# A change to a kernel

A Trainium2 kernel in raw Bass. Each change is traced through the code before it is run; then its result is given, and at the end why.

## The inputs

The reference program's inputs, by name, type and shape:

~~~text
x: float32 [64, 128, 128]
adj: float32 [64, 128, 128]
nodemask: float32 [64, 128]
L0_gnn_weight: float32 [5, 128, 128]
L0_gnn_w_ih: float32 [384, 128]
L0_gnn_w_hh: float32 [384, 128]
L0_gnn_b_ih: float32 [384]
L0_gnn_b_hh: float32 [384]
L1_gnn_W1: float32 [5, 128, 256]
L1_gnn_b1: float32 [5, 256]
L1_gnn_W2: float32 [5, 256, 128]
L1_gnn_b2: float32 [5, 128]
L1_gnn_fusion_w: float32 [5]
L2_gnn_W: float32 [128, 128]
L2_gnn_a: float32 [256, 1]
L2_gnn_gamma: float32 [128]
L2_gnn_beta: float32 [128]
L3_gnn_W_ioux: float32 [256, 128]
L3_gnn_b_ioux: float32 [256]
L3_gnn_W_iouh: float32 [256, 128]
L3_gnn_b_iouh: float32 [256]
L3_gnn_W_coux: float32 [128, 128]
L3_gnn_b_coux: float32 [128]
L3_gnn_W_couh: float32 [128, 128]
L3_gnn_b_couh: float32 [128]
~~~

## The kernel

This version passes the check below. Parts that the changes do not touch are left out, as marked.

~~~python
from contextlib import ExitStack
import concourse.bass as bass
from concourse import mybir
F32 = mybir.dt.float32
BF16 = mybir.dt.bfloat16
ALU = mybir.AluOpType
ACT = mybir.ActivationFunctionType
AX_X = mybir.AxisListType.X
P = 128
B = 64
LAYERS = 5
TILE = 4
COLS = TILE * P
PAIRS = B // (2 * TILE)
S = 8
SPAN = 32
BLOCK_PAIRS = [(k, target) for target in range(1, SPAN // S) for k in range(target)]
REACH = S + 3
FIRST_OF = [sum(REACH - 1 - k for k in range(s)) for s in range(S + 1)]
PARTS = (0, 64, 96)
EPS = 1e-5
ALPHA = 0.2
NEG = -9e15
GROUPS = (list(range(25)), list(range(9)), [0, *range(9, 15)], [6, 7, 8, 12, 13, 14], [3, 4, 5, 9, 10, 11])
JOINTS = 25
ROWS = [n for nodes in GROUPS for n in nodes]
Q = len(ROWS)
FIRST = [sum(len(nodes) for nodes in GROUPS[:g]) for g in range(len(GROUPS))]
HALVES = 2
T1 = 8
def runs(nodes):
    found, at = [], 0
    while at < len(nodes):
        k = 1
        while at + k < len(nodes) and nodes[at + k] == nodes[at] + k:
            k += 1
        found.append((at, nodes[at], k))
        at += k
    return found
def alone(eng, met):
    eng.wait_ge(met, 1)
def gated_convolution(nc, dram, X, adj, keep, consts, norm_t, root_diag, groups_ready, node_degree, degrees_ready):
    with nc.cleanup_on_exit(), ExitStack() as ctx:
        def sb(name, shape):
            return ctx.enter_context(nc.sbuf_tensor(name, shape, F32))
        def sem(name):
            return nc.alloc_semaphore(name)
# ... lines 48 to 78 left out
        ps = ctx.enter_context(nc.psum_tensor("ps0", [P, 8, COLS], F32))
        R, Z, HN, SHARED = (0, 1), (2, 3), (4, 5), (6, 7)
        BOTH = (7, 6, 5, 4, 3)
# ... lines 82 to 94 left out
        agg_copied = sem("agg_copied")
        r_done = sem("r_done")
        z_done = sem("z_done")
        n_done = sem("n_done")
        r_ready = sem("r_ready")
        z_ready = sem("z_ready")
        n_pre_ready = sem("n_pre_ready")
# ... lines 102 to 121 left out
        def graphs(it):
            return bass.ds(it * 2 * TILE, 2 * TILE)
        STEPS = 2 * LAYERS
        TURNED = STEPS - 2
        def first(it):
            return isinstance(it, int) and it == 0
        def last(it):
            return isinstance(it, int) and it == PAIRS - 1
        def pairs(eng, body):
            body(0)
            with eng.Fori(1, PAIRS - 1) as it:
                body(it)
            body(PAIRS - 1)
# ... lines 135 to 137 left out
            def adj_in(it, s, landed):
                part = bass.ds((it * 2 + s) * TILE, TILE)
                sp.dma_start(adj[:, part, :], dram["adj_nm"][:, part, :]).then_inc(landed[s], 16)
# ... lines 141 to 164 left out
        def _(act):
# ... lines 166 to 178 left out
            def take_back(it, s):
                act.wait_ge(turned, it * 2 + s + 1)
                nc.scalar.copy(back[:, s, :], ps[:, HN[s], :]).then_inc(back_ready, 1)
            def pair(it):
                for u in range(STEPS):
                    s, turn = u % 2, it * STEPS + u
                    act.wait_ge(agg_done, turn + 1)
                    nc.scalar.copy(agg_sb[:, s, :], ps[:, SHARED[1 - s], :]).then_inc(agg_copied, 1)
                    act.wait_ge(r_done, turn + 1)
                    nc.scalar.activation(r[:, s, :], ps[:, R[s], :], ACT.Sigmoid, bias=b_rz[:, 0:1]).then_inc(r_ready, 1)
                    act.wait_ge(z_done, turn + 1)
                    nc.scalar.activation(z[:, s, :], ps[:, Z[s], :], ACT.Sigmoid, bias=b_rz[:, 1:2]).then_inc(z_ready, 1)
                    if 0 < u < STEPS - 1:
                        act.wait_ge(rows_done, it * TURNED + u)
# ... lines 193 to 197 left out
                    act.wait_ge(n_pre_ready, turn + 1)
                    nc.scalar.activation(n[:, s, :], n_pre[:, s, :], ACT.Tanh, bias=b_ih[:, 2:3]).then_inc(n_ready, 1)
            pairs(act, pair)
            take_back(PAIRS - 1, 1)
        @block.gpsimd
        def _(pool):
# ... lines 204 to 224 left out
            def reciprocal_root(it, s):
                pool.wait_ge(moments_ready, it * 2 + s + 1)
                nc.gpsimd.tensor_tensor(mv[:, s, :, 1], mv[:, s, :, 1], consts["eps"][:, 0:TILE],
                                        ALU.add).then_inc(var_eps, 1)
                pool.wait_ge(var_eps, it * 2 + s + 1)
                nc.gpsimd.tensor_tensor(rstd[:, s, :], mv[:, s, :, 1], consts["minus_half"][:, 0:TILE],
                                        ALU.pow).then_inc(rstd_ready, 1)
            pool.wait_ge(const_ready, 1)
            def pair(it):
                for u in range(STEPS):
# ... lines 235 to 237 left out
                    pool.wait_ge(z_ready, turn + 1)
                    src = h_in if u < 2 else h
                    nc.gpsimd.tensor_tensor(zh[:, s, :], z[:, s, :], src[:, s, :], ALU.mult).then_inc(zh_ready, 1)
                    if u == 3:
# ... lines 242 to 271 left out
        def _(dve):
            def make_edges(it, s):
                if first(it):
                    dve.wait_ge(adj_first[s], 16)
                else:
                    dve.wait_ge(adj_loaded[s], it * 16)
                nc.vector.tensor_scalar(edges[:, s, :].rearrange("p (b n) -> p b n", b=TILE),
                                        adj[:, bass.ds((it * 2 + s) * TILE, TILE), :],
                                        0.0, None, ALU.not_equal).then_inc(edges_ready, 1)
# ... lines 281 to 300 left out
            def normalise(it, s):
                dve.wait_ge(rstd_ready, it * 2 + s + 1)
                for g in range(TILE):
                    b = it * 2 * TILE + s * TILE + g
                    one = nc.vector.tensor_scalar(X[:, bass.ds(b, 1), :], X[:, bass.ds(b, 1), :], mv[:, s, g, 0:1],
                                                  rstd[:, s, g:g + 1], ALU.subtract, ALU.mult)
                one.then_inc(normed, 1)
            def pair(it):
                for u in range(STEPS):
                    s, turn = u % 2, it * STEPS + u
                    if u < 2 and not first(it):
                        residual(it - 1, s)
                    dve.wait_ge(r_ready, turn + 1)
                    nc.vector.scalar_tensor_tensor(out=n_pre[:, s, :], in0=ps[:, HN[s], :], scalar=b_hh[:, 2:3],
                                                   in1=r[:, s, :], op0=ALU.add, op1=ALU.mult).then_inc(r_used, 1)
# ... lines 316 to 325 left out
                    dve.wait_ge(zh_ready, turn + 1)
                    dst = h_last if u >= STEPS - 2 else h
                    nc.vector.tensor_tensor(dst[:, s, :], n[:, s, :], zh[:, s, :], ALU.add).then_inc(h_ready, 1)
                    if u in (2, 3) and not first(it):
# ... lines 330 to 369 left out
        def _(pe):
# ... lines 371 to 380 left out
            def turn_back(it, s):
                pe.wait_ge(h_ready, it * STEPS + STEPS - 1 + s)
                for g in range(TILE):
                    one = nc.tensor.transpose(ps[:, HN[s], g * P:(g + 1) * P], h_last[:, s, g * P:(g + 1) * P],
                                              consts["identity"][:])
                one.then_inc(turned, 1)
            def hidden_n(state, s, half):
                cols = slice(half * COLS // 2, (half + 1) * COLS // 2)
                nc.tensor.matmul(ps[:, HN[s], cols], w_hh[:, 2, :], state[:, s, cols], start=True, stop=True)
            def pair(it):
                for u in range(STEPS):
                    s, layer, turn = u % 2, u // 2, it * STEPS + u
                    state, rows = (h_in, x_rows) if u < 2 else (h, h_rows)
                    if u < 2:
                        pe.wait_ge(h_loaded[s], (it + 1) * 16)
                        if not first(it):
                            pe.wait_ge(h_ready, turn - 1)
                    else:
                        pe.wait_ge(h_ready, turn - 1)
                        for g in range(TILE):
# ... lines 401 to 403 left out
                    if first(it) and u == 0:
                        pe.wait_ge(w_hh_in, 16)
                    nc.tensor.matmul(ps[:, R[s], :], w_hh[:, 0, :], state[:, s, :], start=True, stop=False)
                    if u < 2:
                        if first(it) and u == 0:
                            pe.wait_ge(both_ready, LAYERS)
                        nc.tensor.matmul(ps[:, Z[s], :], w_hh[:, 1, :], state[:, s, :], start=True, stop=False)
                        pe.wait_ge(rows_loaded[s], (it + 1) * 16)
                        pe.wait_ge(edges_ready, it * 2 + s + 1)
                    else:
                        hidden_n(state, s, 0)
                        pe.wait_ge(rows_copied, it * TURNED + u - 1)
# ... lines 416 to 421 left out
                    if u < 2:
                        if not first(it):
                            pe.wait_ge(back_ready, (it - 1) * 2 + s + 1)
                        hidden_n(state, s, 0)
                    else:
                        nc.tensor.matmul(ps[:, Z[s], :], w_hh[:, 1, :], state[:, s, :], start=True, stop=False)
                    hidden_n(state, s, 1)
                    pe.wait_ge(agg_copied, turn + 1)
                    nc.tensor.matmul(ps[:, R[s], :], w_both[:, layer, 0, :], agg_sb[:, s, :], start=False,
                                     stop=True).then_inc(r_done, 1)
                    nc.tensor.matmul(ps[:, SHARED[s], :], w_both[:, layer, 2, :], agg_sb[:, s, :], start=True,
                                     stop=True).then_inc(n_done, 1)
                    nc.tensor.matmul(ps[:, Z[s], :], w_both[:, layer, 1, :], agg_sb[:, s, :], start=False,
                                     stop=True).then_inc(z_done, 1)
                    if u == 0 and not first(it):
# ... lines 437 to 440 left out
def group_convolution(nc, dram, X, consts, norm_t, root_diag, groups_ready, node_degree, inverse_t, inverse_stored):
    with ExitStack() as ctx:
        def sb(name, shape):
            return ctx.enter_context(nc.sbuf_tensor(name, shape, F32))
        def sem(name):
            return ctx.enter_context(nc.semaphore(name))
        G, SLOTS = len(GROUPS), 4
        ROUNDS = B // T1 // SLOTS
# ... lines 449 to 468 left out
        ps = ctx.enter_context(nc.psum_tensor("ps1", [P, 8, 512], F32))
# ... lines 470 to 477 left out
        fuse_ready = sem("fuse_ready")
        x_ready = [sem(f"x_ready{s}") for s in range(SLOTS)]
        u_done = sem("u_done")
        u_ready = sem("u_ready")
# ... lines 482 to 504 left out
        def bank(k):
            return ps[:, k, 0:T1 * Q].rearrange("p (b q) -> p b q", b=T1)
        def group(ap, g):
            return ap[:, :, FIRST[g]:FIRST[g] + len(GROUPS[g])]
        RUNS = [(FIRST[g] + at, node, k) for g, nodes in enumerate(GROUPS) for at, node, k in runs(nodes)]
        PLACES = [[], []]
        for g in range(1, G):
            for at, node, k in runs(GROUPS[g]):
                free = all(node + k <= other or other + length <= node for _, other, length in PLACES[0])
                PLACES[0 if free else 1].append((FIRST[g] + at, node, k))
        def first(it, s):
            return it * SLOTS * T1 + s * T1
        block = ctx.enter_context(nc.Block())
        @block.sync
        def _(sp):
            sp.dma_start(w1[:], dram["L1_W1"]).then_inc(w_in, 16)
            sp.dma_start(w2[:], dram["L1_W2"]).then_inc(w_in, 16)
            sp.wait_ge(inverse_step, 5)
            sp.dma_start(inverse_t, turned[:]).then_inc(inverse_stored, 16)
            sp.dma_start(dram["inverse_n"], node_degree[:]).then_inc(inverse_stored, 16)
            with sp.Fori(0, ROUNDS) as it:
                for s in range(SLOTS):
                    sp.wait_ge(u_done, it * SLOTS + s + 1)
                    for q, node, k in RUNS:
                        sp.dma_start(x_in[q:q + k, s], X[node:node + k, bass.ds(first(it, s), T1), :]).then_inc(x_ready[s], 16)
            sp.wait_ge(inverse_stored, 32)
        @block.scalar
        def _(act):
# ... lines 533 to 538 left out
            with act.Fori(0, ROUNDS) as it:
# ... lines 540 to 542 left out
                for s in range(SLOTS):
                    act.wait_ge(hid_done, it * SLOTS + s + 1)
                    for g in range(G):
                        one = nc.scalar.activation(group(hid[:, s, 0], g), group(bank(2 * s), g), ACT.Relu,
                                                   bias=b1[:, g, 0:1])
                    one.then_inc(hid0_ready, 1)
                for s in range(SLOTS):
# ... lines 550 to 554 left out
                for s in range(SLOTS):
                    act.wait_ge(out_done, it * SLOTS + s + 1)
                    for g in range(G):
                        one = nc.scalar.activation(group(out_w[:, s], g), group(bank(2 * s), g), ACT.Relu,
                                                   bias=b2w[:, g:g + 1], scale=weight[:, g:g + 1])
                    one.then_inc(out_ready, 1)
        @block.gpsimd
        def _(pool):
            nc.gpsimd.memset(ones_q[:], 1.0).then_inc(ones_set, 1)
            with pool.Fori(0, ROUNDS) as it:
                for s in range(SLOTS):
                    pool.wait_ge(moments_ready, it * SLOTS + s + 1)
                    nc.gpsimd.tensor_tensor(mv[:, s, :, 1], mv[:, s, :, 1], consts["eps"][:, 0:T1],
                                            ALU.add).then_inc(var_eps, 1)
                    pool.wait_ge(var_eps, it * SLOTS + s + 1)
                    nc.gpsimd.tensor_tensor(rstd[:, s, :], mv[:, s, :, 1], consts["minus_half"][:, 0:T1],
                                            ALU.pow).then_inc(rstd_ready, 1)
# ... lines 572 to 641 left out
        def _(pe):
# ... lines 643 to 654 left out
            with pe.Fori(0, ROUNDS) as it:
                for s in range(SLOTS):
                    pe.wait_ge(x_ready[s], (it + 1) * 16 * len(RUNS))
                    pe.wait_ge(summed, it * SLOTS + s + 1)
                    for b in range(T1):
# ... lines 660 to 700 left out
def graph_attention(nc, dram, X, adj, keep, hn, consts):
    with ExitStack() as ctx:
        def sb(name, shape):
            return ctx.enter_context(nc.sbuf_tensor(name, shape, F32))
        def sem(name):
            return ctx.enter_context(nc.semaphore(name))
        SLOTS = 4
        ROUNDS = B // TILE // SLOTS
# ... lines 709 to 718 left out
        xt = sb("xt", [P, SLOTS, COLS])
        wh = sb("wh", [P, SLOTS, COLS])
        score = sb("score", [P, SLOTS, COLS])
        att = sb("att", [P, SLOTS, COLS])
# ... lines 723 to 728 left out
        ps = ctx.enter_context(nc.psum_tensor("ps2", [P, 8, COLS], F32))
# ... lines 730 to 759 left out
        def graph(ap, s, g):
            return ap[:, s, g * P:(g + 1) * P]
        def graphs(ap):
            return ap.rearrange("p (b d) -> p b d", b=TILE)
        block = ctx.enter_context(nc.Block())
        @block.sync
        def _(sp):
            with sp.Fori(0, ROUNDS) as it:
                for s in range(SLOTS):
                    tile = bass.ds((it * SLOTS + s) * TILE, TILE)
                    sp.wait_ge(x_turned, it * SLOTS + s + 1)
                    sp.dma_start(graphs(x_in[:, s]), X[:, tile, :]).then_inc(x_loaded[s], 16)
        @block.scalar
        def _(act):
# ... lines 774 to 778 left out
            with act.Fori(0, ROUNDS) as it:
                def turn(s):
                    return it * SLOTS + s + 1
# ... lines 782 to 787 left out
                for s in range(SLOTS):
                    act.wait_ge(top_ready, turn(s))
                    act.wait_ge(hn_ready, turn(s))
                    for g in range(TILE):
                        one = nc.scalar.activation(graph(att, s, g), graph(score, s, g), ACT.Exp,
                                                   bias=top[:, s, g:g + 1], accum_out=total[:, s, g:g + 1])
                    one.then_inc(exp_ready, 1)
                for s in range(SLOTS):
# ... lines 796 to 801 left out
        def _(pool):
            pool.sem_inc(hn_ready, SLOTS)
            with pool.Fori(0, ROUNDS) as it:
                def turn(s):
                    return it * SLOTS + s + 1
# ... lines 807 to 812 left out
                for s in range(SLOTS):
# ... lines 814 to 818 left out
                    for k, (dst, one, other, op) in enumerate(steps):
# ... lines 820 to 823 left out
                        elif isinstance(other, str):
                            second = consts[other][:, 0:TILE]
                        else:
                            second = other[:, s]
                        nc.gpsimd.tensor_tensor(dst[:, s], one[:, s], second, op).then_inc(
                            scale_step if k < 4 else scale_ready, 1)
                for s in range(SLOTS):
                    pool.wait_ge(head_normed, turn(s))
# ... lines 832 to 838 left out
        def _(dve):
            with dve.Fori(0, ROUNDS) as it:
                def turn(s):
                    return it * SLOTS + s + 1
# ... lines 843 to 845 left out
                for s in range(SLOTS):
                    dve.wait_ge(wh_done, turn(s))
                    nc.vector.tensor_copy(wh[:, s], ps[:, 2 * s + 1, :]).then_inc(wh_ready, 1)
                for s in range(SLOTS):
                    dve.wait_ge(score_copied, turn(s))
# ... lines 851 to 879 left out
        def _(pe):
# ... lines 881 to 885 left out
            with pe.Fori(0, ROUNDS) as it:
                def turn(s):
                    return it * SLOTS + s + 1
# ... lines 889 to 893 left out
                for s in range(SLOTS):
# ... lines 895 to 898 left out
                    one.then_inc(wh_done, 1)
                    nc.tensor.matmul(ps[:, 2 * s, :], wa2[:], xt[:, s], start=True, stop=False)
                    for g in range(TILE):
                        one = nc.tensor.matmul(ps[:, 2 * s, g * P:(g + 1) * P], graph(xt, s, g), wa1[:],
                                               start=False, stop=g == TILE - 1)
                    one.then_inc(score_done, 1)
                for s in range(SLOTS):
# ... lines 906 to 909 left out
                for s in range(SLOTS):
                    pe.wait_ge(att_t_ready, turn(s))
                    pe.wait_ge(wh_ready, turn(s))
                    for g in range(TILE):
                        one = nc.tensor.matmul(ps[:, 2 * s + 1, g * P:(g + 1) * P], graph(att_t, s, g), graph(wh, s, g),
                                               start=True, stop=True)
                    one.then_inc(head_done, 1)
def finish_attention(nc, dram, X, hn, x_fm, consts, x_kept, near_coefs):
    with ExitStack() as ctx:
        def sb(name, shape):
            return ctx.enter_context(nc.sbuf_tensor(name, shape, F32))
        def sem(name):
            return ctx.enter_context(nc.semaphore(name))
        CHUNK = 8
# ... lines 924 to 931 left out
        ps = ctx.enter_context(nc.psum_tensor("ps3", [P, 4, 512], F32))
# ... lines 933 to 945 left out
        ROUNDS = B // CHUNK // 2
# ... lines 947 to 970 left out
        def _(act):
# ... lines 972 to 977 left out
            def normalise(it):
                for s in range(2):
                    alone(act, consts["identity_in"])
                    act.wait_ge(shift_ready, it * 2 + s + 1)
                    for b in range(CHUNK):
                        part = X[:, bass.ds((it * 2 + s) * CHUNK + b, 1), :]
                        one = nc.scalar.activation(part, part, ACT.Identity, bias=shift[:, s, b:b + 1],
                                                   scale=rstd[:, s, b:b + 1])
                    one.then_inc(normed, 1)
            def lay(it):
                for s in range(2):
                    for k in range(2):
                        alone(act, consts["identity_in"])
                        act.wait_ge(turned, it * 2 + s + 5)
                        nc.scalar.copy(x_fm[:, :, bass.ds((it * 2 + s) * CHUNK + k * 4, 4)],
                                       ps[:, 2 * s + k, :].rearrange("p (b n) -> p n b", b=4)).then_inc(laid, 1)
# ... lines 994 to 1018 left out
        def _(dve):
            with dve.Fori(0, ROUNDS) as it:
                for s in range(2):
                    at = (it * 2 + s) * CHUNK
                    dve.wait_ge(rstd_ready, it * 2 + s + 1)
                    dve.wait_ge(gelu_ready, it * 2 + s + 1)
                    part = X[:, bass.ds(at, CHUNK), :]
                    nc.vector.tensor_tensor(part, part, hn[:, bass.ds(at, CHUNK), :], ALU.add).then_inc(added, 1)
                    alone(dve, consts["identity_in"])
                    dve.wait_ge(added, it * 2 + s + 1)
                    for b in range(CHUNK):
                        one = nc.vector.bn_stats(stats[:, s, b, :], X[:, bass.ds(at + b, 1), :])
                    one.then_inc(stats_ready, 1)
                    alone(dve, consts["identity_in"])
# ... lines 1033 to 1040 left out
        def _(pe):
            pe.sem_inc(turned, 4)
            with pe.Fori(0, ROUNDS) as it:
                for s in range(2):
                    pe.wait_ge(staged_in[s], it * 16 + 16)
                    pe.wait_ge(laid, it * 4 + 2 * s + 2)
                    for b in range(CHUNK):
                        one = nc.tensor.transpose(ps[:, 2 * s + b // 4, (b % 4) * P:(b % 4 + 1) * P],
                                                  staged[:, s, b, :], consts["identity"][:])
                    one.then_inc(turned, 1)
def gated_scan(nc, dram, X, adj, x_fm, consts, inverse_t, near_coefs, x_kept, out):
    with ExitStack() as ctx:
        def sb(name, shape, dt=F32):
            return ctx.enter_context(nc.sbuf_tensor(name, shape, dt))
        def sem(name):
            return ctx.enter_context(nc.semaphore(name))
        BLOCKS = SPAN // S
        GB = P // S
        NG = B // GB
        NEAR = SPAN - 1
        wx = sb("wx", [P, 3, P])
        wh = sb("wh3", [P, 3, P])
        bias_x = sb("bias_x", [P, 3])
        bias_h = sb("bias_h", [P, 3])
        bias = sb("bias3", [P, 3])
        same_graph = sb("same_graph", [P, GB, S])
        between = sb("between", [P, P // SPAN, len(BLOCK_PAIRS), NG, S])
        step_mat = sb("step_mat", [P, 2, NG, GB, S])
        inverse_group = sb("inverse_group", [P, NG, P])
        coefs = sb("coefs", [P, 2, FIRST_OF[S], B])
        sums = sb("sums", [P, SPAN, B])
        h_new = sb("h_new", [P, 2, S, B])
        h_nm = sb("h_nm", [P, BLOCKS, NG, P])
        inverse_fm = sb("inverse_fm", [P, SPAN, B])
        result = sb("result", [P, BLOCKS, NG, P])
        stats = sb("stats4", [P, BLOCKS, NG, 6])
        mv = sb("mv4", [P, BLOCKS, NG, 2])
        rstd = sb("rstd4", [P, BLOCKS, NG])
        spare = sb("spare4", [P, 1])
        z = sb("z3", [P, 2, B])
        x_par = sb("x_par", [P, 2, B])
        xr = sb("xr", [P, B])
        near_x = sb("near_x", [P, B])
        near_z = sb("near_z", [P, B])
        fresh = sb("fresh", [P, B])
        z_near_x = sb("z_near_x", [P, B])
        early = sb("early", [P, B])
        zx = sb("zx", [P, 2, B])
        far = sb("far", [P, 2, REACH - 1, B])
        adj_span = sb("adj_span", [P, B, SPAN])
        base_rows = sb("base_rows", [P, 2, 512])
        ps = ctx.enter_context(nc.psum_tensor("ps4", [P, 8, 512], F32))
        R, Z, C, CORR, TURN, SHORT = (0, 1), (2, 3), 4, 5, 6, 7
        TILED = (C, CORR)
        BASE = (TURN, SHORT)
        FOUR = P // SPAN
        identity = consts["identity"]
        def short(at):
            return ps[:, SHORT, at * B:(at + 1) * B]
        r, hc, late = short(0), (short(1), short(2)), short(3)
        w_in, small_in = sem("w3_in"), sem("small3_in")
        between_in, between_ready = sem("between_in"), sem("between_ready")
        coefs_in = [sem(f"coefs_in{k}") for k in range(2)]
        bias_ready = sem("bias_ready")
        step_ready, pair_done = sem("step_mat_ready"), sem("pair_done")
        base_done, sums_ready = sem("base_done"), sem("sums_ready")
        span_copied, rows_even, rows_odd = sem("span_copied"), sem("base_rows_even"), sem("base_rows_odd")
        base_turned, base_read = sem("base_turned"), sem("base_read")
        r_done, z_done, c_done = sem("r3_done"), sem("z3_done"), sem("c3_done")
        r_ready, z_ready, hc_ready = sem("r3_ready"), sem("z3_ready"), sem("hc_ready")
        x_ready, xr_ready = sem("x_par_ready"), sem("xr_ready")
        near_x_ready, near_z_ready, z_near_x_ready = sem("near_x_ready"), sem("near_z_ready"), sem("z_near_x_ready")
        corr_added, early_ready, late_ready = sem("corr_added"), sem("early_ready"), sem("late_ready")
        fresh_ready = sem("fresh_ready")
        far_ready, near_added, far_added = sem("far_ready"), sem("near_added"), sem("far_added")
        zx_ready, h_ready = sem("zx_ready"), sem("h3_ready")
        h_turned, h_nm_ready, rows_in = sem("h_turned"), sem("h_nm_ready"), sem("rows_in")
        inverse_in, kept_in, stored = sem("inverse_fm_in"), sem("kept_in"), sem("stored")
        added, stats_ready, moments_ready = sem("added4"), sem("stats4_ready"), sem("moments4_ready")
        var_eps, rstd_ready, normed = sem("var_eps4"), sem("rstd4_ready"), sem("normed4")
        def old(block, s, nodes=1):
            part = x_fm[:, bass.ds(block * S + s, nodes), :]
            return part.squeeze(1) if nodes == 1 else part
        def last_target(n):
            return n // S * S + (REACH - 1 if n // S + 1 < BLOCKS else S - 1)
        def coef(n, count_from, count):
            p, s = divmod(n, S)
            return coefs[:, p % 2, FIRST_OF[s] + count_from:FIRST_OF[s] + count_from + count]
        FARS = [last_target(n) - n - 1 for n in range(SPAN)]
        FAR_NODES = sum(k > 0 for k in FARS)
        REST_NODES = sum(k > 1 for k in FARS)
        CORRECTIONS = [(1, 2), (1, S - 1), (2, 2), (2, S - 1), (3, 2)]
        def corrections_before(span, p, s):
            return span * len(CORRECTIONS) + sum(at < (p, s) for at in CORRECTIONS)
        block_of_engines = ctx.enter_context(nc.Block())
        @block_of_engines.sync
        def _(sp):
            sp.sem_inc(rows_in, 16)
            sp.dma_start(wx[:], dram["L3_wx"]).then_inc(w_in, 16)
            sp.dma_start(wh[:], dram["L3_wh"]).then_inc(w_in, 16)
            def by_node(rows):
                return rows.rearrange("n (b g) d -> n b (g d)", g=NG)
            def load_coefs(block):
                for s in range(S):
                    rows = FIRST_OF[s + 1] - FIRST_OF[s]
                    sp.dma_start(coefs[:, block % 2, FIRST_OF[s]:FIRST_OF[s + 1]].rearrange("p q b -> p (q b)"),
                                 near_coefs[block * S + s, s + 1:REACH, :].rearrange("q b -> (q b)").unsqueeze(0)
                                 .broadcast_to([P, rows * B])).then_inc(coefs_in[block % 2], 16)
            def load_inverse(span):
                sp.dma_start(inverse_fm[:].rearrange("p i b -> p (i b)"),
                             dram["inverse_n"][span * SPAN:(span + 1) * SPAN, :].rearrange("i b -> (i b)").unsqueeze(0)
                             .broadcast_to([P, SPAN * B])).then_inc(inverse_in, 16)
            def load_kept(span):
                for p in range(BLOCKS):
                    block = span * BLOCKS + p
                    sp.dma_start(result[:, p].rearrange("p g d -> p (g d)"),
                                 by_node(x_kept[block * S:(block + 1) * S])).then_inc(kept_in, 16)
            def store(span):
                for p in range(BLOCKS):
                    block = span * BLOCKS + p
                    sp.dma_start(by_node(out[block * S:(block + 1) * S]),
                                 result[:, p].rearrange("p g d -> p (g d)")).then_inc(stored, 16)
                sp.wait_ge(stored, (span + 1) * BLOCKS * 16)
# ... lines 1164 to 1188 left out
                if span + 1 < P // SPAN:
                    load_kept(span + 1)
        @block_of_engines.scalar
        def _(act):
            act.dma_start(bias_x[:], dram["L3_bx"]).then_inc(small_in, 16)
            act.dma_start(bias_h[:], dram["L3_bh"]).then_inc(small_in, 16)
            act.dma_start(same_graph[:], dram["same_graph"]).then_inc(small_in, 16)
            def lay_rows(block, p):
                act.wait_ge(h_turned, block + 3)
                if p == 0:
                    act.wait_ge(rows_in, block * 16 + 16)
                    act.wait_ge(added, block + 1)
                for half in range(2):
                    nc.scalar.copy(h_nm[:, p, 2 * half:2 * half + 2].rearrange("p g d -> p (g d)"),
                                   ps[:, TURN, half * 2 * P:(half + 1) * 2 * P]).then_inc(h_nm_ready, 1)
            with act.Fori(0, P // SPAN) as span:
                nc.scalar.copy(adj_span[:], adj[:, :, bass.ds(span * SPAN, SPAN)]).then_inc(span_copied, 1)
                for g in range(0, NG, 2):
                    act.wait_ge(base_done, span * NG + g + 1)
                    nc.scalar.copy(base_rows[:, 0], ps[:, TILED[0], :]).then_inc(rows_even, 1)
                act.wait_ge(bias_ready, 1)
                for n in range(SPAN):
                    p, s = divmod(n, S)
                    turn = span * SPAN + n + 1
                    at = slice(s * B, (s + 1) * B)
                    act.wait_ge(r_done, turn)
                    nc.scalar.activation(r, ps[:, R[p % 2], at], ACT.Sigmoid, bias=bias[:, 0:1]).then_inc(r_ready, 1)
                    act.wait_ge(z_done, turn)
                    nc.scalar.activation(z[:, n % 2], ps[:, Z[p % 2], at], ACT.Sigmoid,
                                         bias=bias[:, 1:2]).then_inc(z_ready, 1)
                    act.wait_ge(c_done, turn)
                    nc.scalar.activation(hc[n % 2], ps[:, C, n % 2 * B:(n % 2 + 1) * B], ACT.Tanh,
                                         bias=bias[:, 2:3]).then_inc(hc_ready, 1)
                    if s == 0 and p:
                        lay_rows(span * BLOCKS + p - 1, p - 1)
                lay_rows(span * BLOCKS + BLOCKS - 1, BLOCKS - 1)
        @block_of_engines.gpsimd
        def _(pool):
            pool.wait_ge(small_in, 48)
            pool.wait_ge(between_ready, len(BLOCK_PAIRS))
            def build(span, pair, half):
                groups = slice(2 * half, 2 * half + 2)
                alone(pool, consts["identity_in"])
                pool.wait_ge(pair_done, span * len(BLOCK_PAIRS) + pair + 1)
                nc.gpsimd.tensor_tensor(
                    step_mat[:, pair % 2, groups],
                    between[:, bass.ds(span, 1), pair, groups].squeeze(1).unsqueeze(2).broadcast_to([P, 2, GB, S]),
                    same_graph[:].unsqueeze(1).broadcast_to([P, 2, GB, S]), ALU.mult).then_inc(step_ready, 1)
            when = {(0, 2): 0, (0, 5): 1, (1, 3): 2, (1, 7): 3, (2, 3): 4, (2, 6): 5}
            builds = {p * S + s + half: (pair, half) for (p, s), pair in when.items() for half in range(2)}
            with pool.Fori(0, P // SPAN) as span:
                for n in range(SPAN):
                    p, s = divmod(n, S)
                    turn = span * SPAN + n + 1
                    if n + 1 < SPAN:
                        if s == 0:
                            pool.wait_ge(coefs_in[p % 2], (span * (BLOCKS // 2) + p // 2 + 1) * 16 * S)
                        alone(pool, consts["identity_in"])
                        pool.wait_ge(x_ready, turn)
                        nc.gpsimd.tensor_tensor(near_x[:], x_par[:, n % 2], coef(n, 0, 1).squeeze(1), ALU.mult).then_inc(near_x_ready, 1)
                    if n and FARS[n - 1] > 0:
                        if n > 1:
# ... lines 1251 to 1256 left out
                    pool.wait_ge(z_ready, turn)
                    pool.wait_ge(x_ready, turn)
                    nc.gpsimd.tensor_tensor(zx[:, n % 2], z[:, n % 2], x_par[:, n % 2], ALU.mult).then_inc(zx_ready, 1)
                    if n and FARS[n - 1] > 1:
                        rows, count = slice(n + 2, n + 1 + FARS[n - 1]), FARS[n - 1]
                        if (p, s) in CORRECTIONS:
                            alone(pool, consts["identity_in"])
                            pool.wait_ge(corr_added, corrections_before(span, p, s) + 1)
                        nc.gpsimd.tensor_tensor(sums[:, rows], sums[:, rows], far[:, (n - 1) % 2, 1:count], ALU.add).then_inc(far_added, 1)
                    if n in builds:
                        build(span, *builds[n])
                for p in range(BLOCKS):
                    block = span * BLOCKS + p
                    pool.wait_ge(moments_ready, block + 1)
                    nc.gpsimd.tensor_tensor(mv[:, p, :, 1], mv[:, p, :, 1], consts["eps"][:, 0:NG],
                                            ALU.add).then_inc(var_eps, 1)
                    pool.wait_ge(var_eps, block + 1)
                    nc.gpsimd.tensor_tensor(rstd[:, p], mv[:, p, :, 1], consts["minus_half"][:, 0:NG],
                                            ALU.pow).then_inc(rstd_ready, 1)
        @block_of_engines.vector
        def _(dve):
            dve.wait_ge(small_in, 48)
            nc.vector.tensor_tensor(bias[:], bias_x[:], bias_h[:], ALU.add).then_inc(bias_ready, 1)
            dve.wait_ge(between_in, 16 * (S + 1))
            for pair, (_, target) in enumerate(BLOCK_PAIRS):
                columns = inverse_group[:].rearrange("p g (m i) -> p m g i", i=SPAN)[:, :, :, target * S:(target + 1) * S]
                nc.vector.tensor_tensor(between[:, :, pair], between[:, :, pair], columns, ALU.mult).then_inc(between_ready, 1)
            def after_tanh(span, n):
                p, s = divmod(n, S)
                turn, step = span * SPAN + n + 1, span * NEAR + n + 1
                dve.wait_ge(hc_ready, turn)
                if n + 1 < SPAN:
                    dve.wait_ge(near_z_ready, step)
                    nc.vector.tensor_tensor(late, near_z[:], hc[n % 2], ALU.mult).then_inc(late_ready, 1)
                nc.vector.scalar_tensor_tensor(out=fresh[:], in0=z[:, n % 2], scalar=1.0, in1=hc[n % 2],
                                               op0=ALU.subtract, op1=ALU.mult, reverse0=True).then_inc(fresh_ready, 1)
                if n + 1 < SPAN:
                    dve.wait_ge(early_ready, step)
                    dve.wait_ge(late_ready, step)
                    nc.vector.tensor_tensor(x_par[:, (n + 1) % 2], early[:], late, ALU.add).then_inc(x_ready, 1)
                dve.wait_ge(zx_ready, turn)
                if s == 0:
                    dve.wait_ge(h_turned, span * BLOCKS + p + 1)
                dve.wait_ge(fresh_ready, turn)
                nc.vector.tensor_tensor(h_new[:, p % 2, s], fresh[:], zx[:, n % 2], ALU.add).then_inc(h_ready, 1)
                if FARS[n] > 0:
                    if n > 1:
                        dve.wait_ge(far_added, span * REST_NODES + n - 1)
                    dve.wait_ge(h_ready, turn)
                    nc.vector.tensor_tensor(far[:, n % 2, 0:FARS[n]], coef(n, 1, FARS[n]),
                                            h_new[:, p % 2, s].unsqueeze(1).broadcast_to([P, FARS[n], B]),
                                            ALU.mult).then_inc(far_ready, 1)
            dve.sem_inc(added, 1)
            with dve.Fori(0, P // SPAN) as span:
                dve.wait_ge(inverse_in, span * 16 + 16)
                for g in range(NG):
                    graphs = slice(g * GB, (g + 1) * GB)
                    if g % 2:
                        dve.wait_ge(base_done, span * NG + g + 1)
                        nc.vector.tensor_copy(base_rows[:, 1], ps[:, TILED[1], :]).then_inc(rows_odd, 1)
                    if g:
                        before = slice((g - 1) * GB, g * GB)
                        dve.wait_ge(base_turned, span * NG + g)
                        nc.vector.tensor_tensor(sums[:, :, before], ps[:, BASE[(g - 1) % 2], :].rearrange("p (b i) -> p i b", i=SPAN),
                                                inverse_fm[:, :, before], ALU.mult).then_inc(base_read, 1)
                dve.wait_ge(base_turned, span * NG + NG)
                nc.vector.tensor_tensor(sums[:, :, graphs], ps[:, BASE[1], :].rearrange("p (b i) -> p i b", i=SPAN),
                                        inverse_fm[:, :, graphs], ALU.mult).then_inc(sums_ready, 1)
                dve.wait_ge(sums_ready, span + 1)
                nc.vector.tensor_copy(x_par[:, 0], sums[:, 0]).then_inc(x_ready, 1)
                for n in range(SPAN):
                    p, s = divmod(n, S)
                    turn, step = span * SPAN + n + 1, span * NEAR + n + 1
                    if s == 0:
                        dve.wait_ge(coefs_in[p % 2], (span * (BLOCKS // 2) + p // 2 + 1) * 16 * S)
                    if n:
                        after_tanh(span, n - 1)
                    dve.wait_ge(r_ready, turn)
                    dve.wait_ge(x_ready, turn)
                    nc.vector.tensor_tensor(xr[:], x_par[:, n % 2], r, ALU.mult).then_inc(xr_ready, 1)
                    if n + 1 < SPAN:
                        near = coef(n, 0, 1).squeeze(1)
                        dve.wait_ge(z_ready, turn)
                        nc.vector.scalar_tensor_tensor(out=near_z[:], in0=z[:, n % 2], scalar=1.0, in1=near,
                                                       op0=ALU.subtract, op1=ALU.mult, reverse0=True).then_inc(near_z_ready, 1)
                        dve.wait_ge(near_x_ready, step)
                        nc.vector.tensor_tensor(z_near_x[:], z[:, n % 2], near_x[:], ALU.mult).then_inc(z_near_x_ready, 1)
                        if n:
                            dve.wait_ge(near_added, span * FAR_NODES + min(n, FAR_NODES))
                        if (p, s) in CORRECTIONS:
                            q = (n + 1) % S
                            count = REACH - S if q == 0 else S - q
                            pair = BLOCK_PAIRS.index((p - 1, (n + 1) // S))
                            rows = slice(n + 1, n + 1 + count)
                            dve.wait_ge(pair_done, span * len(BLOCK_PAIRS) + pair + 3)
                            nc.vector.tensor_tensor(sums[:, rows], sums[:, rows], ps[:, CORR, :].rearrange(
                                "p (b i) -> p i b", i=S)[:, q:q + count], ALU.add).then_inc(corr_added, 1)
                            dve.wait_ge(corr_added, corrections_before(span, p, s) + 1)
                        dve.wait_ge(z_near_x_ready, step)
                        nc.vector.tensor_tensor(early[:], sums[:, n + 1], z_near_x[:], ALU.add).then_inc(early_ready, 1)
                after_tanh(span, SPAN - 1)
                for p in range(BLOCKS):
                    block = span * BLOCKS + p
                    dve.wait_ge(h_nm_ready, 2 * (block + 1))
                    dve.wait_ge(kept_in, (span + 1) * BLOCKS * 16)
                    nc.vector.tensor_tensor(result[:, p], result[:, p], h_nm[:, p], ALU.add).then_inc(added, 1)
# ... lines 1363 to 1379 left out
        def _(pe):
# ... lines 1381 to 1383 left out
            def gates_of_x(block, chunk, banks):
                gate, at = chunk // 4, chunk % 4
                nc.tensor.matmul(ps[:, banks[gate], at * 2 * B:(at + 1) * 2 * B], wx[:, gate, :], old(block, 2 * at, 2),
                                 start=at == 0, stop=False, skip_group_check=True)
            def tanh_of_x(block, s):
                nc.tensor.matmul(ps[:, C, 0:2 * B], wx[:, 2, :], old(block, s, 2), start=True, stop=False,
                                 skip_group_check=True)
            def spread(span, pair, g, first):
                k, target = BLOCK_PAIRS[pair]
                if g % 2 == 0:
                    pe.wait_ge(step_ready, (span * len(BLOCK_PAIRS) + pair) * 2 + g // 2 + 1)
                one = nc.tensor.matmul(
                    ps[:, CORR, :].rearrange("p (b g i) -> p g b i", g=NG, i=S)[:, g, :, first:S],
                    h_nm[:, k, g, :], step_mat[:, pair % 2, g, :, first:S], start=k == 0 and g == 0, stop=True,
                    skip_group_check=True)
                if g == NG - 1:
                    one.then_inc(pair_done, 1)
            def turn_block(span, p):
                pe.wait_ge(h_ready, span * SPAN + (p + 1) * S)
                for g in range(NG):
                    one = nc.tensor.transpose(ps[:, TURN, g * P:(g + 1) * P],
                                              h_new[:, p % 2].rearrange("p n (b g) -> p g n b", g=NG)[:, g], identity[:])
                one.then_inc(h_turned, 1)
# ... lines 1407 to 1409 left out
            with pe.Fori(0, P // SPAN) as span:
# ... lines 1411 to 1414 left out
                def turn_base(g):
                    if g % 2:
                        pe.wait_ge(rows_odd, span * 2 + g // 2 + 1)
                    else:
                        pe.wait_ge(rows_even, span * 2 + g // 2 + 1)
                    if g > 1:
                        pe.wait_ge(base_read, span * (NG - 1) + g - 1)
                    for k in range(NG):
                        one = nc.tensor.transpose(ps[:, BASE[g % 2], k * P:(k + 1) * P], base_rows[:, g % 2, k * P:(k + 1) * P],
                                                  identity[:])
                    one.then_inc(base_turned, 1)
                for g in range(NG):
                    if g > 1:
                        turn_base(g - 2)
                    for k in range(NG):
                        for c in range(FOUR):
                            b = g * GB + k * FOUR + c
                            one = nc.tensor.matmul(ps[c * SPAN:(c + 1) * SPAN, TILED[g % 2], k * P:(k + 1) * P],
                                                   adj_span[:, b, :], X[:, b, :], start=True, stop=True)
                    one.then_inc(base_done, 1)
                turn_base(NG - 2)
                turn_base(NG - 1)
                tanh_of_x(span * BLOCKS, 0)
                for n in range(SPAN):
                    p, s = divmod(n, S)
                    block, turn = span * BLOCKS + p, span * SPAN + n + 1
                    column = slice(s * B, (s + 1) * B)
                    pe.wait_ge(x_ready, turn)
                    nc.tensor.matmul(ps[:, R[p % 2], column], wh[:, 0, :], x_par[:, n % 2], start=False, stop=True,
                                     skip_group_check=True).then_inc(r_done, 1)
                    nc.tensor.matmul(ps[:, Z[p % 2], column], wh[:, 1, :], x_par[:, n % 2], start=False, stop=True,
                                     skip_group_check=True).then_inc(z_done, 1)
                    nearest = BLOCK_PAIRS.index((p - 1, p)) if p else None
                    if p and s == 1:
                        if p > 1:
                            pe.wait_ge(corr_added, corrections_before(span, p, s))
                        pe.wait_ge(h_nm_ready, 2 * block - 1)
                        spread(span, nearest, 0, REACH - S)
                    if p and s == 2:
                        spread(span, nearest, 3, REACH - S)
                    pe.wait_ge(xr_ready, turn)
                    nc.tensor.matmul(ps[:, C, n % 2 * B:(n % 2 + 1) * B], wh[:, 2, :], xr[:], start=False, stop=True,
                                     skip_group_check=True).then_inc(c_done, 1)
                    if p and s == 0:
                        if p == 1:
                            pe.wait_ge(sums_ready, span + 1)
                        else:
                            pe.wait_ge(h_nm_ready, 2 * (block - 1))
                        turn_block(span, p - 1)
                    if p and s == 1:
                        spread(span, nearest, 1, REACH - S)
                        pe.wait_ge(h_nm_ready, 2 * block)
                        spread(span, nearest, 2, REACH - S)
                    distant = [(pair, g) for pair, (k, target) in enumerate(BLOCK_PAIRS) if target == p + 1 and k < p
                               for g in range(NG)]
                    if s == 3 and p in spread_slots:
                        pe.wait_ge(corr_added, corrections_before(span, p, s))
                    for at in spread_slots.get(p, {}).get(s, ()):
                        pair, g = distant[at]
                        spread(span, pair, g, 0)
                    if p + 1 < BLOCKS:
# ... lines 1476 to 1481 left out
def graph_layers(nc, dram, out):
    with ExitStack() as ctx:
        def sb(name, shape):
            return ctx.enter_context(nc.sbuf_tensor(name, shape, F32))
        def sem(name):
            return ctx.enter_context(nc.semaphore(name))
        X = sb("X", [P, B, P])
# ... lines 1489 to 1495 left out
        near_coefs = nc.dram_tensor("near_coefs", (P, REACH, B), F32, kind="Internal").ap()
        with ExitStack() as groups:
            norm_t = groups.enter_context(nc.sbuf_tensor("norm_t", [Q, B, Q], F32))
            root_diag = groups.enter_context(nc.sbuf_tensor("root_diag", [Q, B, Q], F32))
            groups_ready = groups.enter_context(nc.semaphore("groups_ready"))
# ... lines 1501 to 1504 left out
        x_fm = ctx.enter_context(nc.sbuf_tensor("x_fm", [P, P, B], F32))
        with ExitStack() as attention:
            hn = attention.enter_context(nc.sbuf_tensor("hn", [P, B, P], F32))
# ... lines 1508 to 1510 left out
def kernel(**inputs):
# ... lines 1512 to 1514 left out
    def lay(a):
        return np.ascontiguousarray(a)
# ... lines 1517 to 1526 left out
    G = len(GROUPS)
# ... lines 1528 to 1534 left out
    for s in range(S):
        for at in PARTS:
            select[at + s, s] = 1.0
    node = np.arange(P)
    gate = a["L3_gnn_W_ioux"].reshape(2, P, P).transpose(2, 0, 1), a["L3_gnn_W_iouh"].reshape(2, P, P).transpose(2, 0, 1)
# ... lines 1540 to 1577 left out
    }
    nc = bacc.Bacc("TRN2", target_bir_lowering=False, num_devices=1)
    dram = {name: nc.dram_tensor(f"in_{name}", v.shape, F32, kind="ExternalInput").ap() for name, v in arrays.items()}
    dram["inverse_t"] = nc.dram_tensor("inverse_t", (B, P), F32, kind="Internal").ap()
    dram["inverse_n"] = nc.dram_tensor("inverse_by_node", (P, B), F32, kind="Internal").ap()
    dram["x_kept"] = nc.dram_tensor("x_kept_scratch", (P, B, P), F32, kind="Internal").ap()
    dram["parts"] = nc.dram_tensor("parts_scratch", (P, 3, S * B), BF16, kind="Internal").ap()
    out = nc.dram_tensor("out_nm", (P, B, P), F32, kind="ExternalOutput").ap()
# ... lines 1586 to 1589 left out
~~~

## The check

Each version is built for the chip and then run in the instruction-level simulator with its race detector on. The run must end, and the outputs must be finite and agree with the reference within bounds. A version can fail by a data race, a semaphore race, a deadlock, NaN or inf, wrong values, a read of memory that it has not written, or a refusal by the build. The simulator fills memory that was never written with NaN and refuses most reads of bytes that still belong to an earlier tile. The race detector takes semaphore waits and drains, with what follows from them, as order. Queue order serves between TensorE's matmuls and transposes, except in the row-tile case below; on another engine it does not order a compute instruction's write after an earlier compute instruction's read, whatever the distance. It also counts as data races, when nothing orders them, two engines on one PSUM bank and 32-partition quadrant, reads included; two matmuls from different row tiles of one tiling mode into one bank and quadrant; and two Pool instructions in which different Q7 cores both read or both write the same 16 partitions, the cores being counted from each operand's start partition. A wait on an engine's compute instruction covers its earlier compute instructions. Most reads of SBUF or PSUM bytes last written under another tensor's name are refused, padding included.

## Change 1, to the kernel above

~~~diff
--- before.py
+++ after.py
@@ -1085,6 +1085,8 @@
         fresh = sb("fresh", [P, B])
         z_near_x = sb("z_near_x", [P, B])
         early = sb("early", [P, B])
+        r = sb("r3", [P, B])
+        late = sb("late", [P, B])
         zx = sb("zx", [P, 2, B])
         far = sb("far", [P, 2, REACH - 1, B])
         adj_span = sb("adj_span", [P, B, SPAN])
@@ -1097,7 +1099,7 @@
         identity = consts["identity"]
         def short(at):
             return ps[:, SHORT, at * B:(at + 1) * B]
-        r, hc, late = short(0), (short(1), short(2)), short(3)
+        hc = (short(1), short(2))
         w_in, small_in = sem("w3_in"), sem("small3_in")
         between_in, between_ready = sem("between_in"), sem("between_ready")
         coefs_in = [sem(f"coefs_in{k}") for k in range(2)]
@@ -1212,7 +1214,7 @@
                     turn = span * SPAN + n + 1
                     at = slice(s * B, (s + 1) * B)
                     act.wait_ge(r_done, turn)
-                    nc.scalar.activation(r, ps[:, R[p % 2], at], ACT.Sigmoid, bias=bias[:, 0:1]).then_inc(r_ready, 1)
+                    nc.scalar.activation(r[:], ps[:, R[p % 2], at], ACT.Sigmoid, bias=bias[:, 0:1]).then_inc(r_ready, 1)
                     act.wait_ge(z_done, turn)
                     nc.scalar.activation(z[:, n % 2], ps[:, Z[p % 2], at], ACT.Sigmoid,
                                          bias=bias[:, 1:2]).then_inc(z_ready, 1)
@@ -1287,13 +1289,13 @@
                 dve.wait_ge(hc_ready, turn)
                 if n + 1 < SPAN:
                     dve.wait_ge(near_z_ready, step)
-                    nc.vector.tensor_tensor(late, near_z[:], hc[n % 2], ALU.mult).then_inc(late_ready, 1)
+                    nc.vector.tensor_tensor(late[:], near_z[:], hc[n % 2], ALU.mult).then_inc(late_ready, 1)
                 nc.vector.scalar_tensor_tensor(out=fresh[:], in0=z[:, n % 2], scalar=1.0, in1=hc[n % 2],
                                                op0=ALU.subtract, op1=ALU.mult, reverse0=True).then_inc(fresh_ready, 1)
                 if n + 1 < SPAN:
                     dve.wait_ge(early_ready, step)
                     dve.wait_ge(late_ready, step)
-                    nc.vector.tensor_tensor(x_par[:, (n + 1) % 2], early[:], late, ALU.add).then_inc(x_ready, 1)
+                    nc.vector.tensor_tensor(x_par[:, (n + 1) % 2], early[:], late[:], ALU.add).then_inc(x_ready, 1)
                 dve.wait_ge(zx_ready, turn)
                 if s == 0:
                     dve.wait_ge(h_turned, span * BLOCKS + p + 1)
@@ -1333,7 +1335,7 @@
                         after_tanh(span, n - 1)
                     dve.wait_ge(r_ready, turn)
                     dve.wait_ge(x_ready, turn)
-                    nc.vector.tensor_tensor(xr[:], x_par[:, n % 2], r, ALU.mult).then_inc(xr_ready, 1)
+                    nc.vector.tensor_tensor(xr[:], x_par[:, n % 2], r[:], ALU.mult).then_inc(xr_ready, 1)
                     if n + 1 < SPAN:
                         near = coef(n, 0, 1).squeeze(1)
                         dve.wait_ge(z_ready, turn)
@@ -1439,9 +1441,19 @@
                     p, s = divmod(n, S)
                     block, turn = span * BLOCKS + p, span * SPAN + n + 1
                     column = slice(s * B, (s + 1) * B)
-                    pe.wait_ge(x_ready, turn)
-                    nc.tensor.matmul(ps[:, R[p % 2], column], wh[:, 0, :], x_par[:, n % 2], start=False, stop=True,
-                                     skip_group_check=True).then_inc(r_done, 1)
+                    if n:
+                        step = span * NEAR + n
+                        pe.wait_ge(early_ready, step)
+                        nc.tensor.matmul(ps[:, R[p % 2], column], wh[:, 0, :], early[:], start=False, stop=False,
+                                         skip_group_check=True)
+                        pe.wait_ge(late_ready, step)
+                        nc.tensor.matmul(ps[:, R[p % 2], column], wh[:, 0, :], late[:], start=False, stop=True,
+                                         skip_group_check=True).then_inc(r_done, 1)
+                        pe.wait_ge(x_ready, turn)
+                    else:
+                        pe.wait_ge(x_ready, turn)
+                        nc.tensor.matmul(ps[:, R[p % 2], column], wh[:, 0, :], x_par[:, n % 2], start=False, stop=True,
+                                         skip_group_check=True).then_inc(r_done, 1)
                     nc.tensor.matmul(ps[:, Z[p % 2], column], wh[:, 1, :], x_par[:, n % 2], start=False, stop=True,
                                      skip_group_check=True).then_inc(z_done, 1)
                     nearest = BLOCK_PAIRS.index((p - 1, p)) if p else None
~~~

### Trace

1. The hunks, in order.
   - Two SBUF tensors of 64 fp32 per partition, "r3" and "late", are added beside `early`.
   - `r` and `late` leave PSUM bank 7 (`SHORT`). Only `hc` stays, at `short(1)` and `short(2)`.
   - ScalarE writes `r[:]` in SBUF instead of bank 7, still incrementing `r_ready`.
   - VectorE writes `late[:]` and reads it in the `x_par` add. The semaphores are the same.
   - VectorE reads `r[:]` in the `xr` product.
   - TensorE: for `n > 0` the R matmul from `x_par` becomes two, from `early` and from `late`, with waits on `early_ready` and `late_ready`. The `x_ready` wait moves behind them. For `n = 0` the old form stays.

2. Space and names. Growth is 512 bytes per partition. The printed `gated_scan` tensors come to about 95 KiB, but `consts`, `keep` and the rest are partly left out, so no full total can be formed. The growth is small. Neither "r3" nor "late" appears as another printed tensor name; "r3_done" and "r3_ready" are semaphores.

3. Who writes the bytes first? `r[:]` is written whole by the Sigmoid activation at every n before `dve.wait_ge(r_ready, turn)`. `late[:]` is written whole in `after_tanh(span, n-1)` before either reader's `late_ready` wait. `early[:]` is written whole by VectorE in iteration n-1. At span 0, n = 0, TensorE takes the else branch and touches neither `early` nor `late`. No unwritten bytes are read.

4. Semaphore counts. VectorE increments `early_ready` once per n from 0 to 30 (`if n + 1 < SPAN`), and `late_ready` once per `after_tanh(span, n)` with n from 0 to 30, so each rises by 31 a span.
   - Span 0, n = 1: TensorE waits for 0*31 + 1 = 1. The first `early` is the value for node 1, and so is the first `late`.
   - Span 1, n = 16: it waits for 31 + 16 = 47. VectorE's iteration 15 of span 1 makes `early` number 31 + 16 = 47, built from `sums[:, 16]`.
   - Span 3, n = 31: it waits for 93 + 31 = 124, which is the last increment, 4*31.

   All increments of each semaphore come from VectorE in its queue order, so no two engines' increments can meet one wait. A second waiting engine changes no count.

5. Can TensorE wait in a cycle? The old R matmul at n waited on `x_ready`, whose add itself waits on `early_ready` and `late_ready` of the same step. The new waits are therefore prerequisites of the old one. The correction behind `early` needs `pair_done`, produced by spreads from earlier TensorE steps; that already had to precede `x_ready`. `late` needs `hc_ready` of n-1, from `c_done` of n-1, also issued earlier on TensorE. No cycle is added.

6. Can VectorE overwrite `early` while the new matmul reads it? The matmul at n reads the value for n. The next write is in VectorE's iteration n, after `dve.wait_ge(r_ready, turn)`. That `r_ready` comes from the activation after `act.wait_ge(r_done, turn)`. `r_done` sits on the `late` matmul, which follows the `early` matmul on TensorE. The Trainium skill states on its TensorE page that matmuls start and complete in program order. The increment therefore covers both reads. With n = 5: the write of `early` for node 6 comes after `r_ready` of node 5, after both matmuls. Across a span, `early` for n = 31 is read before that step's `r_done`; the next write is at n = 0 of the following span, behind later `r_ready` counts.

7. And `late`? Its next write is in `after_tanh(span, n)`, called in iteration n+1, or at n = 31 not made in that span. Iteration n has already waited on `r_ready` for n, so the TensorE read is over. VectorE's own earlier read, the `x_par` add for n, is also an issue, since queue order does not serve there. `dve.wait_ge(x_ready, turn)` before `xr` at n waits for that add. The same wait covers the add's read of `early`. Both are ordered.

8. The single `r` buffer: the activation at n+1 writes it after `r_done` of n+1. That now needs only `early_ready` and `late_ready` of step n+1, not `x_ready`. Is the `xr` read at n finished by then? `xr` precedes the `early` instruction in VectorE's iteration n, and a wait on an engine's compute instruction covers its earlier compute instructions. `early_ready` on TensorE, then `r_done` on ScalarE, order the overwrite. At a span start the old `x_ready` wait does it.

9. PSUM bank of R. The new matmul starts sooner, possibly before `x_ready`. ScalarE reads bank `R[p % 2]` at n-1 for the neighbouring column of the same bank. With n = 5, both use `R[0]`, bank 0, all quadrants, so an overlap would be a collision. The `early` for n = 5 is produced in iteration 4 after `dve.wait_ge(r_ready, turn)` for node 4, so that Sigmoid has finished. ScalarE may still be reading `C`, in bank 4, or writing bank 7; these are other banks. At n = 8 the target changes to bank 1, whose last ScalarE reader is older still. No VectorE instruction printed reads R.

10. What else moved ahead of `x_ready`? Only the two R matmuls. `pe.wait_ge(x_ready, turn)` still stands before the Z matmul, so spreads, C matmuls, block transposes and the left-out gate issues keep their order. `x_par`'s reader in R is gone for n > 0; its Z reader and `xr` remain with their old waits.

11. Accumulation. `gates_of_x` starts the bank with `start=at == 0` and fills all 4*128 = 512 columns. Per the Trainium skill's PSUM page, a later matmul without the first flag adds where the bit is set. Both new matmuls use `start=False`, so column s becomes wx·x + wh·`early` + wh·`late`. Since `x_par` is `early` + `late`, the gate is the same up to fp32 rounding. The intermediate value is not read, because `r_done` is on the second matmul only. The issuing lines of `gates_of_x` are left out; the old R matmul added to that same group.

12. Bank 7 now holds only `hc` and the base transposes. `turn_base(1)` of the next span waits on `rows_odd`, a VectorE copy after the last `fresh`, the last reader of `hc`. The first `hc` write of a span follows `c_done`, hence `xr_ready`, which comes after VectorE's reads of `BASE[1]`. For `hc` at n+1, `xr` at n+1 follows `after_tanh(span, n)`, so VectorE has left the bank.

13. Operand legality. TensorE's moving operands `early` and `late` are SBUF fp32 [128, 64] with `wh[:, 0, :]` [128, 128], the same form as `x_par`. The VectorE adds and products have two SBUF inputs, both starting at partition 0, so no quadrant mismatch arises. ScalarE writing SBUF is legal.

14. Weighing. No fault was found. The riskiest access is TensorE's earlier R matmul reading `early` and writing a bank ScalarE just read. It is closed on both sides by `dve.wait_ge(r_ready, turn)`, before `early` is written and before it is rewritten. The remaining doubt is the unseen space total and gate lines. The forecast is that the version passes.

Verdict before the run: it passes the check (chance of passing: 92 in 100).

### Result

The version passed the check. It also gave the right result on a Trainium2 chip.

## Why change 1 passed

A near version failed with a data race:

~~~text
PsumBankConflict: PSUM bank conflict (core 0): Activation WRITE(ps4) and the earlier DVE READ(ps4) both use PSUM bank 7, partitions 0-31, and nothing orders them: the earlier instruction is DVE instruction #1516 and engine Activation is only synchronized with DVE instructions through #1515.
[cut]
~~~

From that version to this one:

~~~diff
--- before.py
+++ after.py
@@ -1086,4 +1086,5 @@
         z_near_x = sb("z_near_x", [P, B])
         early = sb("early", [P, B])
+        r = sb("r3", [P, B])
         late = sb("late", [P, B])
         zx = sb("zx", [P, 2, B])
@@ -1099,5 +1100,5 @@
         def short(at):
             return ps[:, SHORT, at * B:(at + 1) * B]
-        r, hc = short(0), (short(1), short(2))
+        hc = (short(1), short(2))
         w_in, small_in = sem("w3_in"), sem("small3_in")
         between_in, between_ready = sem("between_in"), sem("between_ready")
@@ -1214,5 +1215,5 @@
                     at = slice(s * B, (s + 1) * B)
                     act.wait_ge(r_done, turn)
-                    nc.scalar.activation(r, ps[:, R[p % 2], at], ACT.Sigmoid, bias=bias[:, 0:1]).then_inc(r_ready, 1)
+                    nc.scalar.activation(r[:], ps[:, R[p % 2], at], ACT.Sigmoid, bias=bias[:, 0:1]).then_inc(r_ready, 1)
                     act.wait_ge(z_done, turn)
                     nc.scalar.activation(z[:, n % 2], ps[:, Z[p % 2], at], ACT.Sigmoid,
@@ -1335,5 +1336,5 @@
                     dve.wait_ge(r_ready, turn)
                     dve.wait_ge(x_ready, turn)
-                    nc.vector.tensor_tensor(xr[:], x_par[:, n % 2], r, ALU.mult).then_inc(xr_ready, 1)
+                    nc.vector.tensor_tensor(xr[:], x_par[:, n % 2], r[:], ALU.mult).then_inc(xr_ready, 1)
                     if n + 1 < SPAN:
                         near = coef(n, 0, 1).squeeze(1)
~~~

The place that could most easily break is PSUM bank 7, through an order the change removes. Before it, TensorE waited `pe.wait_ge(x_ready, turn)` before the R matmul. The `x_par` add that raises `x_ready` is queued after `fresh`, which reads `hc` in bank 7, and a wait on an engine's compute instruction covers its earlier compute instructions. So the Sigmoid writing `r` in bank 7 came after that read.

Now, for `n > 0`, `r_done` needs only `early_ready` and `late_ready`. The `late` product is queued just before `fresh`, so ScalarE can start the next Sigmoid while `fresh` reads `hc[n % 2]`. The near version kept `r` at `short(0)`. Its message has an Activation write and DVE read #1516 on bank 7, ordered only through #1515. The message does not name the lines; #1515 is likely the `late` product, #1516 `fresh`, the write `r`.

Here `nc.scalar.activation(r[:], ...)` writes SBUF. ScalarE's next bank 7 write in the step is the Tanh into `hc`, behind `c_done`, hence `xr_ready`; `xr` follows `fresh` on VectorE.

The deciding rule, in the check and the Trainium skill's PSUM page, is that two engines may not use one bank and quadrant unordered, even at different columns.

The trace in hindsight. The forecast was right. Step 12 decided it: bank 7 keeps only `hc` and the base transposes, and `xr` follows `after_tanh`. Step 8 covers the overwrite of `r` in SBUF. Neither says that the earlier Sigmoid would meet `fresh` had `r` stayed in bank 7, and step 14 ranks the bank R access as riskiest instead.

Step 13 is false in "The VectorE adds and products have two SBUF inputs": the `late` product takes `near_z[:]` from SBUF and `hc[n % 2]` from PSUM; the `x_par` add and the `xr` product do have two.

Steps 2 and 11 left the space total and the issuing of `gates_of_x` to unprinted lines; the passing build and values settle both for this version.

To carry over. When a consumer's wait moves from a late instruction to earlier ones on the same engine, list the reads queued between them, and check every PSUM bank that the instructions released early will write, by bank and quadrant rather than by column.
